# A change to a kernel

A Trainium2 kernel in raw Bass. Each change is traced through the code before it is run; then its result is given, and at the end why.

## The reference

~~~python
import numpy as np
import jax
import jax.numpy as jnp
def _softmax(x, axis=-1):
    return jax.nn.softmax(x, axis=axis)
def _gelu(x):
    return jax.nn.gelu(x, approximate=True)
def _silu(x):
    return jax.nn.silu(x)
def _sigmoid(x):
    return jax.nn.sigmoid(x)
def _layernorm(x, axis=-1, eps=1e-05):
    m = jnp.mean(x, axis=axis, keepdims=True)
    v = jnp.var(x, axis=axis, keepdims=True)
    return (x - m) / jnp.sqrt(v + eps)
def _scatter_add(tgt, idx, src, axis=0):
    return tgt.at[idx].add(src)
def _segment_sum(src, seg, n):
    return jax.ops.segment_sum(src, seg, n)
kernel_name = 'mk_macaron_d1_jaxref_r8_adf06d'
def setup_inputs(seed: int=0):
    np.random.seed(seed)
    _w = jnp.asarray
    def _L0_attn_setup():
        import jax, jax.numpy as jnp
        import numpy as np
        HIDDEN = 256
        NUM_HEADS = 16
        NUM_KV_HEADS = 4
        HEAD_DIM = 128
        ROPE_BASE = 10000.0
        def apply_rope(x):
            B, H, S, D = x.shape
            half = D // 2
            inv_freq = 1.0 / ROPE_BASE ** (jnp.arange(half, dtype=jnp.float32) / half)
            ang = jnp.arange(S, dtype=jnp.float32)[:, None] * inv_freq[None, :]
            cos = jnp.cos(ang).astype(x.dtype)
            sin = jnp.sin(ang).astype(x.dtype)
            x1, x2 = (x[..., :half], x[..., half:])
            return jnp.concatenate([x1 * cos - x2 * sin, x1 * sin + x2 * cos], axis=-1)
        key = jax.random.key(seed)
        ks = jax.random.split(key, 6)
        B, S = (2, 256)
        sd = 1.0 / np.sqrt(HIDDEN)
        x = jax.random.normal(ks[0], (B, S, HIDDEN), dtype=jnp.float32)
        wq = jax.random.normal(ks[1], (NUM_HEADS * HEAD_DIM, HIDDEN), dtype=jnp.float32) * sd
        wk = jax.random.normal(ks[2], (NUM_KV_HEADS * HEAD_DIM, HIDDEN), dtype=jnp.float32) * sd
        wv = jax.random.normal(ks[3], (NUM_KV_HEADS * HEAD_DIM, HIDDEN), dtype=jnp.float32) * sd
        wo = jax.random.normal(ks[4], (HIDDEN, NUM_HEADS * HEAD_DIM), dtype=jnp.float32) * sd
        key_weights = jnp.ones((NUM_HEADS,), dtype=jnp.float32)
        return {'x': x, 'wq': wq, 'wk': wk, 'wv': wv, 'wo': wo, 'key_weights': key_weights}
    _L0_attn_in = _L0_attn_setup()
    def _L0_ffn_setup():
        import jax, jax.numpy as jnp
        import numpy as np
        TOP_K = 2
        EPS = 1e-06
        key = jax.random.key(seed)
        ks = jax.random.split(key, 5)
        B, S, D, E = (4, 256, 256, 8)
        sd = 1.0 / np.sqrt(D)
        return {'x': jax.random.normal(ks[0], (B, S, D), jnp.float32), 'router_w': jax.random.normal(ks[1], (D, E), jnp.float32) * sd, 'router_b': jnp.zeros((E,), jnp.float32), 'expert_w': jax.random.normal(ks[2], (E, D, D), jnp.float32) * sd, 'expert_b': jnp.zeros((E, D), jnp.float32), 'proj_w': jax.random.normal(ks[3], (D, D), jnp.float32) * sd, 'proj_b': jnp.zeros((D,), jnp.float32), 'norm_w': jnp.ones((D,), jnp.float32)}
    _L0_ffn_in = _L0_ffn_setup()
    _d = {'L0_attn_x': _L0_attn_in['x'], 'L0_attn_wq': _L0_attn_in['wq'], 'L0_attn_wk': _L0_attn_in['wk'], 'L0_attn_wv': _L0_attn_in['wv'], 'L0_attn_wo': _L0_attn_in['wo'], 'L0_attn_key_weights': _L0_attn_in['key_weights'], 'L0_ffn_router_w': _L0_ffn_in['router_w'], 'L0_ffn_router_b': _L0_ffn_in['router_b'], 'L0_ffn_expert_w': _L0_ffn_in['expert_w'], 'L0_ffn_expert_b': _L0_ffn_in['expert_b'], 'L0_ffn_proj_w': _L0_ffn_in['proj_w'], 'L0_ffn_proj_b': _L0_ffn_in['proj_b'], 'L0_ffn_norm_w': _L0_ffn_in['norm_w']}
    _x0 = _d['L0_attn_x']
    _d['L0_attn_x'] = jax.random.normal(jax.random.fold_in(jax.random.key(seed), 1), (4, 512, 256), dtype=_x0.dtype)
    del _x0
    return _d
def reference(L0_attn_x, L0_attn_wq, L0_attn_wk, L0_attn_wv, L0_attn_wo, L0_attn_key_weights, L0_ffn_router_w, L0_ffn_router_b, L0_ffn_expert_w, L0_ffn_expert_b, L0_ffn_proj_w, L0_ffn_proj_b, L0_ffn_norm_w):
    def _L0_attn_ref(x, wq, wk, wv, wo, key_weights):
        import jax, jax.numpy as jnp
        import numpy as np
        HIDDEN = 256
        NUM_HEADS = 16
        NUM_KV_HEADS = 4
        HEAD_DIM = 128
        ROPE_BASE = 10000.0
        def apply_rope(x):
            B, H, S, D = x.shape
            half = D // 2
            inv_freq = 1.0 / ROPE_BASE ** (jnp.arange(half, dtype=jnp.float32) / half)
            ang = jnp.arange(S, dtype=jnp.float32)[:, None] * inv_freq[None, :]
            cos = jnp.cos(ang).astype(x.dtype)
            sin = jnp.sin(ang).astype(x.dtype)
            x1, x2 = (x[..., :half], x[..., half:])
            return jnp.concatenate([x1 * cos - x2 * sin, x1 * sin + x2 * cos], axis=-1)
        B, S, _ = x.shape
        g = NUM_HEADS // NUM_KV_HEADS
        scale = HEAD_DIM ** (-0.5)
        q = (x @ wq.T).reshape(B, S, NUM_HEADS, HEAD_DIM).transpose(0, 2, 1, 3)
        k = (x @ wk.T).reshape(B, S, NUM_KV_HEADS, HEAD_DIM).transpose(0, 2, 1, 3)
        v = (x @ wv.T).reshape(B, S, NUM_KV_HEADS, HEAD_DIM).transpose(0, 2, 1, 3)
        q = apply_rope(q)
        k = apply_rope(k)
        k = jnp.repeat(k, g, axis=1)
        v = jnp.repeat(v, g, axis=1)
        k = k * key_weights[None, :, None, None]
        scores = jnp.einsum('bhqd,bhkd->bhqk', q, k) * scale
        causal = jnp.triu(jnp.ones((S, S), dtype=bool), k=1)
        scores = jnp.where(causal, -jnp.inf, scores)
        attn = jax.nn.softmax(scores, axis=-1)
        out = jnp.einsum('bhqk,bhkd->bhqd', attn, v)
        out = out.transpose(0, 2, 1, 3).reshape(B, S, NUM_HEADS * HEAD_DIM)
        return out @ wo.T
    def _L0_ffn_ref(x, router_w, router_b, expert_w, expert_b, proj_w, proj_b, norm_w):
        import jax, jax.numpy as jnp
        import numpy as np
        TOP_K = 2
        EPS = 1e-06
        B, S, D = x.shape
        E = router_b.shape[0]
        logits = jnp.einsum('bsd,de->bse', x, router_w) + router_b
        topk_vals, topk_idx = jax.lax.top_k(logits, TOP_K)
        topk_w = jax.nn.softmax(topk_vals, axis=-1)
        full_w = jnp.sum(jax.nn.one_hot(topk_idx, E, dtype=x.dtype) * topk_w[..., None], axis=-2)
        xf = x.reshape(-1, D)
        h = jnp.einsum('td,edf->etf', xf, expert_w) + expert_b[:, None, :]
        expert_out = jax.nn.silu(h)
        combined = jnp.einsum('etf,te->tf', expert_out, full_w.reshape(-1, E)).reshape(B, S, D)
        out = jnp.einsum('bsd,df->bsf', combined, proj_w) + proj_b
        y = x + out
        rms = jnp.sqrt(jnp.mean(y * y, axis=-1, keepdims=True) + EPS)
        return norm_w * (y / rms)
    x = L0_attn_x
    x = x + 0.5 * _L0_ffn_ref(_layernorm(x, axis=-1), L0_ffn_router_w, L0_ffn_router_b, L0_ffn_expert_w, L0_ffn_expert_b, L0_ffn_proj_w, L0_ffn_proj_b, L0_ffn_norm_w)
    x = x + _L0_attn_ref(_layernorm(x, axis=-1), L0_attn_wq, L0_attn_wk, L0_attn_wv, L0_attn_wo, L0_attn_key_weights)
    x = x + 0.5 * _L0_ffn_ref(_layernorm(x, axis=-1), L0_ffn_router_w, L0_ffn_router_b, L0_ffn_expert_w, L0_ffn_expert_b, L0_ffn_proj_w, L0_ffn_proj_b, L0_ffn_norm_w)
    return x
_drawn_inputs = setup_inputs
def setup_inputs(seed=0):
    import zlib
    import numpy as np
    out = dict(_drawn_inputs(seed))
    spreads = {'L0_attn_key_weights': (1.0, 0.2),
     'L0_ffn_router_b': (0.0, 0.1),
     'L0_ffn_expert_b': (0.0, 0.271),
     'L0_ffn_proj_b': (0.0, 0.1),
     'L0_ffn_norm_w': (1.0, 0.2)}
    factors = {}
    for name, (base, spread) in spreads.items():
        noise = np.random.default_rng([zlib.crc32(name.encode()), seed]).standard_normal(out[name].shape)
        drawn = base * np.exp(spread * noise) if base else spread * noise
        out[name] = jnp.asarray(drawn.astype(out[name].dtype))
    for name, factor in factors.items():
        out[name] = (out[name] * factor).astype(out[name].dtype)
    return out
~~~

## The kernel

This version passes the check below. Parts that the changes do not touch are left out, as marked.

~~~python
from contextlib import ExitStack
import numpy as np
import concourse.bass as bass
from concourse import mybir
F32 = mybir.dt.float32
F32R = mybir.dt.float32r
U32 = mybir.dt.uint32
ALU = mybir.AluOpType
ACT = mybir.ActivationFunctionType
P = 128
D = 256
C = D // P
BATCH, SEQ = 4, 512
# ... lines 14 to 16 left out
HEADS, KV, HD = 16, 4, 128
G = HEADS // KV
# ... lines 19 to 23 left out
GW = C * QKV + G * D
COLS = C * E + C * D + E * C
ROWS = 2 * D + 2 * E + HEADS
# ... lines 27 to 34 left out
def ffn_phase(nc, tag, d, shared, step_sems, passed, first, split, out):
    x, ident, z, zh, zl, e_raw, wa_hi, wa_lo, cosT, sinT, ga, gb, gc, vT = shared
    raw_done, vt_done, wb_in, swap_in = step_sems
    with ExitStack() as ctx:
# ... lines 39 to 52 left out
        rows = sb("rows", [P, ROWS])
# ... lines 54 to 103 left out
        RING = len(ex_ps)
# ... lines 105 to 111 left out
        LAST = BATCH - 1
# ... lines 113 to 117 left out
        def _(sp):
# ... lines 119 to 135 left out
            for e in range(E):
                if first:
                    sp.dma_start(e_raw[:, e, :], d["expert_w"][e]).then_inc(e_in[e], 16)
                if e == 1:
                    sp.dma_start(rows[:], d["rows"].partition_broadcast(P)).then_inc(rows_in, 16)
# ... lines 141 to 174 left out
        def _(pool):
# ... lines 176 to 183 left out
            def residual(j):
                if first or not (isinstance(j, int) and j == 0):
                    pool.wait_ge(z_done, BT * (j - J0) + BT)
                pool.tensor_tensor(zres[:, bass.ds((j % 2) * BT, BT), :], z[:],
                                   p_bias.unsqueeze(1).to_broadcast([P, BT, D]), ALU.add).then_inc(zres_done, 1)
# ... lines 189 to 198 left out
            def add_rows(i):
                pool.wait_ge(xn_done, BT * i + BT)
                xb = x[:, bass.ds(i * BT, BT), :]
                pool.tensor_tensor(xb, xb, y[:], ALU.add).then_inc(x_done, 1)
            def body(i, prev, more):
# ... lines 204 to 209 left out
                for j, e in enumerate(SUMS if more else SUMS[:2]):
                    for f in range(C):
# ... lines 212 to 218 left out
                        pool.tensor_tensor(acc[:, f, :], acc[:, f, :], u_ring[n % 4][:], ALU.add).then_inc(acc_done, 1)
# ... lines 220 to 223 left out
                if not more:
                    for f in range(C):
                        e3, e4 = (u_ring[(C * e + f) % 4] for e in (3, 4))
                        pool.wait_ge(mult_done, MULT0 + C * E * i + C * 4 + f + 1)
                        pool.tensor_tensor(e4[:], e4[:], e3[:], ALU.add).then_inc(acc_done, 1)
                    for f in range(C):
# ... lines 230 to 232 left out
                        pool.tensor_tensor(e4[:], e4[:], last5[:, f, :], ALU.add).then_inc(acc_done, 1)
# ... lines 234 to 248 left out
        def _(dve):
            dve.sem_inc(mult_done, MULT0)
            def norm_stats(j):
# ... lines 252 to 260 left out
                dve.tensor_scalar(ve[:], mv[:, :, 1], LN_EPS, None, ALU.add).then_inc(ln_var, 1)
            def norm_rows(j):
# ... lines 263 to 268 left out
                for t in range(BT):
                    dve.tensor_scalar(z[:, t, :], x[:, bass.ds(b * BT + t, 1), :], mv[:, t, 0:1], rs[:, t:t + 1],
                                      ALU.subtract, ALU.mult).then_inc(z_done, 1)
            def z_rest(j):
                for c in range(C):
                    dve.wait_ge(zhi_done, C * (j - J0) + c + 1)
                    to = bass.ds(block_of(j) * SEQ, SEQ)
                    dve.tensor_tensor(zl[:, c, to], t_ps[c][:], zh[:, c, to].bitcast(F32), ALU.subtract).then_inc(zlo_done, 1)
            def gating(j):
# ... lines 278 to 280 left out
                dve.tensor_tensor(l0[:], lp[:, :, E:2 * E], r_bias.unsqueeze(1).to_broadcast([P, BT, E]),
                                  ALU.add).then_inc(gate, 1)
                dve.wait_ge(gate, g + 1)
                dve.tensor_tensor(lg[:], lp[:, :, 0:E], l0[:], ALU.add).then_inc(gate, 1)
# ... lines 285 to 288 left out
                dve.tensor_tensor(gap[:].unsqueeze(2), top[:, :, 0:1], top[:, :, 1:2], ALU.subtract).then_inc(gap_done, 1)
# ... lines 290 to 298 left out
                dve.tensor_scalar(w0[:], th[:], 0.5, 0.5, ALU.mult, ALU.add).then_inc(gate, 1)
                dve.tensor_scalar(w1[:], th[:], -0.5, 0.5, ALU.mult, ALU.add).then_inc(gate, 1)
# ... lines 301 to 304 left out
                dve.tensor_tensor(full[:], oh0[:], oh1[:], ALU.add).then_inc(gate, 1)
# ... lines 306 to 309 left out
                dve.tensor_tensor(fw[:, :, E:2 * E], full[:], full_hi[:].bitcast(F32), ALU.subtract).then_inc(fw_done, 1)
            def expert_rest(e):
                dve.wait_ge(e_hi_done, e + 1)
                dve.tensor_tensor(e_lo[:, e, :], e_raw[:, e, :], e_hi[:, e, :].bitcast(F32), ALU.subtract).then_inc(e_lo_done, 1)
            def sum_rest(i):
                for f in range(C):
                    dve.wait_ge(chi_done, C * i + f + 1)
                    dve.tensor_tensor(cl[:, f, :], acc[:, f, :], ch[:, f, :].bitcast(F32), ALU.subtract).then_inc(clo_done, 1)
            def add_sixth(f):
                e6, e7 = s_ring[(C * 6 + f) % 4], s_ring[(C * 7 + f) % 4]
                dve.wait_ge(mult_done, MULT0 + C * E * LAST + C * 7 + f + 1)
                dve.tensor_tensor(e7[:], e7[:], e6[:], ALU.add).then_inc(pair_done, 1)
            def add_middle(f):
# ... lines 323 to 325 left out
                dve.tensor_tensor(e7[:], e7[:], u_ring[(C * 4 + f) % 4][:], ALU.add).then_inc(pair_done, 1)
            def last_rest():
                for f in range(C):
                    dve.wait_ge(chi_done, C * BATCH + f + 1)
                    dve.tensor_tensor(cl_last[:, f, :], s_ring[(C * 7 + f) % 4][:], ch_last[:, f, :].bitcast(F32),
                                      ALU.subtract).then_inc(clo_done, 1)
            def add_last_residual(t):
# ... lines 333 to 336 left out
                dve.tensor_tensor(y[:, t, :], ex_ps[t][:, 0:D], zres[:, (LAST % 2) * BT + t, :], ALU.add).then_inc(yadd_done, 1)
            def add_residual(i, u):
# ... lines 339 to 342 left out
                dve.tensor_tensor(y[:, 2 * u:2 * u + 2, :], w_ps[u][:].rearrange("p (t d) -> p t d", t=2),
                                  zres[:, bass.ds((i % 2) * BT + 2 * u, 2), :], ALU.add).then_inc(yadd_done, 1)
            def mean_square(i):
                dve.wait_ge(sq_done, BT * i + BT)
                dve.tensor_scalar(ms[:], ss[:], 1.0 / D, RMS_EPS, ALU.mult, ALU.add).then_inc(rms, 1)
# ... lines 348 to 352 left out
            def group_rest(i, half):
                part = slice(half * GW // 2, (half + 1) * GW // 2)
                dve.wait_ge(a_hi_done, 2 * i + half + 1)
                dve.tensor_tensor(a_lo[:, part], a_raw[:, part], a_hi[:, part].bitcast(F32), ALU.subtract).then_inc(a_lo_done, 1)
            def body(i, prev, more):
# ... lines 358 to 371 left out
                for e in range(E):
# ... lines 373 to 393 left out
                    if e == 0 and not prev:
# ... lines 395 to 397 left out
                        dve.tensor_tensor(p_lo[:], p_raw, p_hi[:].bitcast(F32), ALU.subtract).then_inc(p_split, 1)
# ... lines 399 to 404 left out
                    if more and e in (5, 7):
                        dve.wait_ge(mult_done, MULT0 + C * E * i + C * e + C)
                        for f in range(C):
                            even, odd = u_ring[(C * (e - 1) + f) % 4], u_ring[(C * e + f) % 4]
                            dve.tensor_tensor(odd[:], odd[:], even[:], ALU.add).then_inc(pair_done, 1)
# ... lines 410 to 426 left out
            dve.tensor_tensor(r_hl[:, :, E:2 * E], r_raw, r_hl[:, :, 0:E].bitcast(F32), ALU.subtract).then_inc(r_split, 1)
# ... lines 428 to 455 left out
            for u in range(2):
                half = slice(2 * u, 2 * u + 2)
                dve.wait_ge(sq_done, BT * LAST + 2 * u + 2)
                dve.tensor_scalar(ms[:, half], ss[:, half], 1.0 / D, RMS_EPS, ALU.mult, ALU.add).then_inc(rms, 1)
            if first:
                z_rest(BATCH + 1)
            for u in range(2):
# ... lines 463 to 467 left out
                xb = x[:, LAST * BT + 2 * u:LAST * BT + 2 * u + 2, :]
                dve.tensor_tensor(xb, xb, y[:, 2 * u:2 * u + 2, :], ALU.add).then_inc(x_done, 1)
        @block.scalar
        def _(act):
            act.sem_inc(silu_done, SILU0)
            def z_lead(j):
                for c in range(C):
                    act.wait_ge(tz_done, C * (j - J0) + c + 1)
                    act.activation(zh[:, c, bass.ds(block_of(j) * SEQ, SEQ)], t_ps[c][:], ACT.Copy).then_inc(zhi_done, 1)
            def logits_out(j):
                act.wait_ge(rout_done, j + 1)
                act.activation(rT[:], t_ps[0][0:2 * E, :], ACT.Copy).then_inc(rT_done, 1)
# ... lines 480 to 482 left out
            def weights_out(j):
                act.wait_ge(tw_done, j + 1)
                act.activation(wT[:], t_ps[0][0:2 * E, :], ACT.Copy).then_inc(wT_done, 1)
            def expert_lead(e):
                if first:
                    act.wait_ge(e_in[e], 16)
                act.activation(e_hi[:, e, :], e_raw[:, e, :], ACT.Copy).then_inc(e_hi_done, 1)
# ... lines 490 to 496 left out
            def sum_lead(i):
                for f in range(C):
                    act.wait_ge(acc_done, ACC * i + (C if isinstance(i, int) and i == LAST else ACC - C) + f + 1)
                    act.activation(ch[:, f, :], acc[:, f, :], ACT.Copy).then_inc(chi_done, 1)
            def last_lead():
                for f in range(C):
                    act.wait_ge(pair_done, PAIRS * LAST + 2 * f + 2)
                    act.activation(ch_last[:, f, :], s_ring[(C * 7 + f) % 4][:], ACT.Copy).then_inc(chi_done, 1)
            def squares(i):
                for t in range(BT):
                    act.wait_ge(yadd_done, 2 * i + (t if isinstance(i, int) and i == LAST else t // 2) + 1)
                    act.activation(sq[:, t, :], y[:, t, :], ACT.Square, accum_out=ss[:, t:t + 1]).then_inc(sq_done, 1)
            def group_lead(i, half):
# ... lines 510 to 513 left out
                part = slice(half * GW // 2, (half + 1) * GW // 2)
                act.activation(a_hi[:, part], a_raw[:, part], ACT.Copy).then_inc(a_hi_done, 1)
            def step_out(k):
                act.wait_ge(ex_done, C * E * BATCH + k + 1)
                if k < NR:
                    if k == 0:
                        act.wait_ge(a_lo_done, C * KV)
                    act.activation(raw[k], step_ps[k][:], ACT.Copy).then_inc(raw_done, 1)
                else:
                    act.activation(vT[:], step_ps[k][:], ACT.Copy).then_inc(vt_done, 1)
            def body(i, prev, more):
# ... lines 525 to 536 left out
                else:
# ... lines 538 to 544 left out
                    act.activation(p_hi[:], p_raw, ACT.Copy).then_inc(e_hi_done, 1)
# ... lines 546 to 579 left out
        def _(pe):
# ... lines 581 to 606 left out
            def expert(i, e, chunks=range(C)):
                if isinstance(i, int) and i == 0:
                    pe.wait_ge(e_lo_done, e + 1)
                for f in chunks:
                    n = C * e + f
                    pe.wait_ge(silu_done, C * E * i + n + 1)
                    bank = ex_ps[n % RING][:]
# ... lines 614 to 628 left out
            def project(i):
                pe.wait_ge(clo_done, C * i + C)
                for u in range(2):
                    for t in range(2):
                        tok = slice((2 * u + t) * P, (2 * u + t + 1) * P)
# ... lines 634 to 639 left out
            def project_first():
                pe.wait_ge(clo_done, C * LAST + C)
                for t in range(BT):
                    pe.wait_ge(silu_done, C * E * BATCH + t + 1)
                    tok, o = slice(t * P, (t + 1) * P), ex_ps[t][:, 0:D]
# ... lines 645 to 648 left out
            def project_rest():
                for f in range(C):
                    pe.wait_ge(clo_done, C * BATCH + f + 1)
                    for t in range(BT):
                        tok, o = slice(t * P, (t + 1) * P), ex_ps[t][:, 0:D]
# ... lines 654 to 732 left out
def attention_phase(nc, d, shared, step_sems, passed, split):
    x, ident, z, zh, zl, _, wa_hi, wa_lo, cosT, sinT, ga, gb, gc, vT = shared
    raw_done, vt_done, wb_in, swap_in = step_sems
    wb, raw, swap = step_buffers(ga, gb, gc)
    with ExitStack() as ctx:
# ... lines 738 to 743 left out
        STEPS = KV * BATCH
# ... lines 745 to 747 left out
        FILL = (((0, 0, 4 * P),), ((1, 0, 3 * P), (3, 3 * P, P)), ((2, 0, 2 * P),))
        NF = len(FILL)
# ... lines 750 to 754 left out
        wo = [sb(f"wo{n}", [P, G, D], F32R) for n in range(2)]
        rot = [sb(f"rot{n}", [P, SEQ]) for n in range(2)]
        kh, kl = sb("kh", [P, 2, SEQ], F32R), sb("kl", [P, 2, SEQ], F32R)
        qh, ql = sb("qh", [P, G, SEQ], F32R), sb("ql", [P, G, SEQ], F32R)
        vh, vl = sb("vh", [P, BT, HD], F32R), sb("vl", [P, BT, HD], F32R)
        sm = [sb(f"sm{n}", [P, TRI]) for n in range(2)]
        pr = [sb(f"pr{n}", [P, TRI]) for n in range(2)]
        low, tot, inv = ([sb(f"{n}{k}", [P, BT]) for k in range(2)] for n in ("low", "tot", "inv"))
# ... lines 763 to 768 stand in the diff
        o_ps = ps("o", [P, SEQ])
        PLACE = {3: (0, 0), 2: (1, 0), 0: (1, 3 * P), 1: (2, 0)}
        mask_in, wa_in, wo_in = (sem(n) for n in ("mask_in", "wa_in", "wo_in"))
        ln_stats, ln_aggr, ln_var, rstd_done, z_done = (sem(n) for n in ("ln_stats", "ln_aggr", "ln_var", "rstd_done", "z_done"))
# ... lines 773 to 776 left out
        ex_done, hi_done, lo_done, oh_done, ol_done = (sem(n) for n in ("ex_done", "hi_done", "lo_done", "oh_done", "ol_done"))
        mx_done, inv_done, nm_done, xu_done = (sem(n) for n in ("mx_done", "inv_done", "nm_done", "xu_done"))
        sin_done, sum_done, ql_done, early = (sem(n) for n in ("sin_done", "sum_done", "ql_done", "early"))
        NORMS = ((0, BATCH - 2, pj), (1, BATCH - 1, pj), (2, 0, sc[:2]))
        EARLY = 3
        WA0 = 32
        LO0 = 2
        OL0 = 1
        K, Q0, V, Q1, VT, Q2, Q3 = range(7)
        BANK = {K: 0, Q0: 1, V: 0, Q1: 1, VT: 0, Q2: 1, Q3: 1}
        OUT_BANK = (1, 0)
# ... lines 788 to 791 left out
        TAIL = BASE + FULL * (STEPS - 3)
        def proj_fill(t, k):
            if isinstance(t, int) and t == 0:
                return BEFORE
            if k in (K, Q0):
                if isinstance(t, int) and t < 3:
                    return 1 + k if t == 1 else BEFORE + 5 + k
                return BASE + FULL * (t - 3) + 7 + k
            if isinstance(t, int) and t == 1:
                return BEFORE + 1 + [Q1, V, Q2, Q3, None, None, VT].index(k)
            if isinstance(t, int) and t == STEPS - 1 and k == VT:
                return TAIL + FULL - 2
            return BASE + FULL * (t - 2) + 1 + NEXT.index(k)
        def out_fill(s, u):
            if isinstance(s, int) and s >= STEPS - 2:
                return TAIL + FULL - 2 + 2 * (s - (STEPS - 2)) + u + 1
# ... lines 808 to 810 left out
        def _(sp):
# ... lines 812 to 815 left out
            def load_wo(g):
                for n in range(2):
                    sp.dma_start(wo[n][:].rearrange("p h n -> p (h n)").bitcast(F32),
# ... lines 819 to 841 left out
            last = BATCH * (KV - 1)
# ... lines 843 to 847 left out
        def _(pool):
            def rest(s, r):
                pool.wait_ge(qh_done, NR * s + r + 1)
                to, lead = ((kl, kh) if r == 0 else (ql, qh))
                k = bass.ds(s % 2, 1) if r == 0 else slice(r - 1, r)
                pool.tensor_tensor(to[:, k, :], rot[r % 2][:].unsqueeze(1), lead[:, k, :].bitcast(F32),
                                   ALU.subtract).then_inc(ql_done, 1)
            def rotate(s, r):
# ... lines 856 to 864 left out
                if isinstance(s, int) and s == 0 and r == EARLY:
                    pool.wait_ge(qh_done, EARLY)
                pool.tensor_tensor(rot[r % 2][:], rot[r % 2][:], swap[r], ALU.add).then_inc(sum_done, 1)
# ... lines 868 to 870 left out
            def rope(s):
                rotate(s, 0)
                for r in range(1, NR):
                    rest(s, r - 1)
# ... lines 875 to 880 left out
            for r in range(EARLY + 1, NR):
                rest(0, r - 1)
# ... lines 883 to 885 left out
            with pool.Fori(1, STEPS) as s:
                rest(s - 1, NR - 1)
                rope(s)
            rest(STEPS - 1, NR - 1)
            rstd(2)
        @block.vector
        def _(dve):
            dve.sem_inc(wa_in, WA0)
            dve.sem_inc(lo_done, LO0)
            dve.sem_inc(ol_done, OL0)
            def norm_stats(k, b, banks):
                if k == 2:
                    dve.wait_ge(xu_done, 2 * (STEPS - BATCH + b + 1))
# ... lines 899 to 904 left out
                dve.tensor_scalar(ve[:, k], mv[:, k, :, 1], LN_EPS, None, ALU.add).then_inc(ln_var, 1)
            def norm_rows(k, b, banks):
# ... lines 907 to 909 left out
                for t in range(BT):
                    dve.tensor_scalar(z[:, t, :], x[:, b * BT + t, :], mv[:, k, t, 0:1], rs[:, k, t:t + 1],
                                      ALU.subtract, ALU.mult).then_inc(z_done, 1)
            def z_rest(k, b, banks):
                for c in range(C):
                    dve.wait_ge(zhi_done, C * k + c + 1)
                    to = slice(b * SEQ, (b + 1) * SEQ)
                    dve.tensor_tensor(zl[:, c, to], banks[c][:], zh[:, c, to].bitcast(F32), ALU.subtract).then_inc(zlo_done, 1)
            def mask_min(n, h):
                for k, i in enumerate(QT):
                    bank, col = PLACE[i]
                    if k == 0 and not (isinstance(n, int) and n < 2):
                        dve.wait_ge(ex_done, BT * (n - 1)).then_inc(passed, 1)
                    if col == 0:
                        dve.wait_ge(sc_ready, 3 * n + bank + 1).then_inc(passed, 1)
                    w = (i + 1) * P
                    dve.tensor_tensor_reduce(out=sm[h % 2][:, OFF[i]:OFF[i] + w], in0=sc[bank][:, col:col + w],
                                             in1=mask[:, SEQ - w:SEQ], scale=1.0, scalar=3e38, op0=ALU.add, op1=ALU.min,
# ... lines 928 to 932 left out
                for i in range(BT):
                    a = pr[h % 2][:, OFF[i]:OFF[i] + (i + 1) * P]
                    dve.tensor_scalar(a, a, inv[h % 2][:, i:i + 1], None, ALU.mult).then_inc(nm_done, 1)
            def prob_rest(n, h, k):
                dve.wait_ge(hi_done, NF * n + k + 1)
# ... lines 938 to 955 stand in the diff
                    h1, h2 = (h + 1) % G, (h + 2) % G
                    more1, more2 = not last or h + 1 < G, not last or h + 2 < G
                    if more2:
                        mask_min(n + 2, h2)
# ... lines 960 to 962 left out
                    if first and h < 2:
                        norm_rows(*NORMS[h])
                    if last and h == 2:
                        norm_rows(*NORMS[2])
# ... lines 967 to 978 stand in the diff
                        prob_rest(n + 1, h1, 2)
                    if first and h < 2:
                        z_rest(*NORMS[h])
                    if last and h == 2:
# ... lines 983 to 986 left out
            def early_sum(r):
# ... lines 988 to 990 left out
                dve.tensor_tensor(rot[r % 2][:], rot[r % 2][:], swap[r], ALU.add).then_inc(sum_done, 1)
            def early_rest(r):
                to, lead = (kl[:, 0, :], kh[:, 0, :]) if r == 0 else (ql[:, r - 1, :], qh[:, r - 1, :])
                dve.wait_ge(qh_done, r + 1)
                dve.tensor_tensor(to, rot[r % 2][:], lead.bitcast(F32), ALU.subtract).then_inc(ql_done, 1)
# ... lines 996 to 1013 left out
            normalise(1, 1)
            prob_rest(0, 0, 2)
            value_rest(0)
            step(0, True, False)
# ... lines 1018 to 1024 stand in the diff
                for c in range(C):
                    act.wait_ge(tz_done, C * k + c + 1)
                    act.activation(zh[:, c, b * SEQ:(b + 1) * SEQ], banks[c][:], ACT.Copy).then_inc(zhi_done, 1)
            def raw_out(s, r):
                if not (isinstance(s, int) and s == 0):
                    act.wait_ge(sum_done, NR * (s - 1) + r + 1)
                act.wait_ge(pj_ready, proj_fill(s, QFILL[r]))
                act.activation(raw[r], pj[BANK[QFILL[r]]][:], ACT.Copy).then_inc(raw_done, 1)
            def rotated_lead(s, r):
                act.wait_ge(sum_done, NR * s + r + 1)
                to = kh[:, bass.ds(s % 2, 1), :] if r == 0 else qh[:, r - 1:r, :]
                act.activation(to, rot[r % 2][:].unsqueeze(1), ACT.Copy).then_inc(qh_done, 1)
            def value_out(s):
                act.wait_ge(pj_ready, proj_fill(s, V))
                act.activation(vT[:], pj[BANK[V]][:], ACT.Copy).then_inc(vt_done, 1)
            def value_lead(s):
                act.wait_ge(pj_ready, proj_fill(s, VT))
                act.activation(vh[:].rearrange("p t d -> p (t d)"), pj[BANK[VT]][:], ACT.Copy).then_inc(vh_done, 1)
            def exps(n, h, tiles=QT):
                for i in tiles:
                    k = QT.index(i)
                    act.wait_ge(mx_done, BT * n + k + 1)
                    if k == 0 and not (isinstance(n, int) and n < 2):
                        act.wait_ge(pt_ready, NF * (n - 1))
                    cols = slice(OFF[i], OFF[i] + (i + 1) * P)
                    act.activation(pr[h % 2][:, cols], sm[h % 2][:, cols], ACT.Exp, bias=low[h % 2][:, i:i + 1],
                                   scale=-1.0, accum_out=tot[h % 2][:, i:i + 1]).then_inc(ex_done, 1)
            def prob_lead(n, h, k):
# ... lines 1053 to 1061 stand in the diff
                    h1, h2 = (h + 1) % G, (h + 2) % G
                    more1, more2 = ahead or h + 1 < G, ahead or h + 2 < G
                    if more2:
                        exps(n + 2, h2, QT[:1])
                    if more1:
# ... lines 1067 to 1071 left out
                    if h == 0 and ahead:
# ... lines 1073 to 1076 left out
                    if h in (1, 2) and ahead:
                        raw_out(s + 1, h + 2)
                    if h == G - 1 and ahead == 2:
                        raw_out(s + 2, 0)
                        raw_out(s + 2, 1)
                    if h == 0 and ahead:
# ... lines 1083 to 1089 stand in the diff
                        prob_lead(n + 1, h1, 2)
                    if h > 0 and ahead:
                        rotated_lead(s + 1, h + 1)
                    if first and h < 2:
                        z_lead(*NORMS[h])
                    if first and h == 0:
                        rotated_lead(s + 1, 1)
                    if not ahead and h == 2:
# ... lines 1098 to 1114 left out
            with act.Fori(1, STEPS - 2) as s:
                step(s, False, 2)
            step(STEPS - 2, False, 1)
            step(STEPS - 1, False, 0)
        @block.tensor
        def _(pe):
            def transpose_z(k, b, banks):
# ... lines 1122 to 1126 left out
                if k == 2:
                    pe.wait_ge(mx_done, BT * G * STEPS)
# ... lines 1129 to 1132 left out
            def project(s, fill, col):
                b = bass.ds((s % BATCH) * SEQ, SEQ)
                (hi, lo), col = (wa, col) if col < 2 * HD else (wb, col - 2 * HD)
                w = slice(col, col + HD)
                bank = pj[BANK[fill]][:]
                for c in range(C):
                    pe.matmul(bank, hi[:, c, w], zh[:, c, b], start=(c == 0), stop=False)
                    pe.matmul(bank, hi[:, c, w], zl[:, c, b], start=False, stop=False)
                    r = pe.matmul(bank, lo[:, c, w], zh[:, c, b], start=False, stop=(c == C - 1))
                r.then_inc(pj_ready, 1)
            def key(t):
                pe.wait_ge(wa_in, 32 * (t // BATCH) + WA0)
                if isinstance(t, int) and t == 2:
                    pe.wait_ge(vt_done, 2)
                elif not isinstance(t, int) or t > 2:
                    pe.wait_ge(xu_done, 2 * (t - 3) + 2)
                project(t, K, 0)
            def query(t, h):
                if h == 0 and not (isinstance(t, int) and t == 1):
# ... lines 1152 to 1154 left out
                if h == 2 and not (isinstance(t, int) and t < 2):
                    pe.wait_ge(xu_done, 2 * (t - 2) + 1)
                elif h > 0:
                    pe.wait_ge(raw_done, NR * t + h + 1)
                project(t, (Q0, Q1, Q2, Q3)[h], (h + 1) * HD)
            def value(t):
                pe.wait_ge(vl_done, t)
                project(t, V, (G + 1) * HD)
            def value_T(t, after_key):
# ... lines 1164 to 1166 left out
                elif t > 0:
                    pe.wait_ge(xu_done, 2 * (t - 2) + 2)
                for k in range(BT):
                    r = pe.transpose(pj[BANK[VT]][:, k * P:(k + 1) * P], vT[:, k * P:(k + 1) * P], ident[:])
                r.then_inc(pj_ready, 1)
            def scores(n, s, h):
                pe.wait_ge(ql_done, NR * s + h + 2)
                key_row = bass.ds(s % 2, 1)
                for i in QT:
                    bank, col = PLACE[i]
                    if col == 0 and not (isinstance(n, int) and n == 0):
                        pe.wait_ge(mx_done, BT * (n - 1) + (1, 3, 4)[bank])
                    w = (i + 1) * P
                    o, q = sc[bank][:, col:col + w], slice(i * P, (i + 1) * P)
# ... lines 1181 to 1186 left out
            def transpose_p(n, h, fills):
                for k in fills:
                    if k == 0:
                        pe.wait_ge(nm_done, BT * n + BT)
                    pe.wait_ge(lo_done, NF * n + k + 1)
                    for kt, col, _ in FILL[k]:
                        for i in range(kt, BT):
                            r = pe.transpose(pt[(NF * h + k) % 2][:, col + (i - kt) * P:col + (i - kt + 1) * P],
                                             pr[h % 2][:, OFF[i] + kt * P:OFF[i] + (kt + 1) * P], ident[:])
                    r.then_inc(pt_ready, 1)
            def weigh(n, s, h):
                pe.wait_ge(ol_done, n + 1)
                if h == 0:
                    pe.wait_ge(vl_done, s + 1)
                for k in range(NF):
                    pe.wait_ge(lo_done, LO0 + NF * n + k + 1)
                    for kt, col, w in FILL[k]:
                        o = o_ps[:, kt * P:SEQ]
                        a = slice(FCOL[k] + col, FCOL[k] + col + w)
                        end = k == NF - 1
                        pe.matmul(o, vh[:, kt, :], pth[h % 2][:, a], start=(kt == 0), stop=False)
# ... lines 1208 to 1219 stand in the diff
                        else:
                            pe.wait_ge(vl_done, STEPS)
                    elif u == 0:
                        pe.wait_ge(raw_done, NR * (s + 2) + 3)
                    else:
# ... lines 1225 to 1235 stand in the diff
                    n = G * s + h
                    h1, h2 = (h + 1) % G, (h + 2) % G
                    more1, more2 = ahead or h + 1 < G, ahead or h + 2 < G
                    if more2:
                        scores(n + 2, s if h + 2 < G else s + 1, h2)
                    if more1:
                        transpose_p(n + 1, h1, (0, 1))
                    if h == 0:
                        if ahead:
# ... lines 1245 to 1251 stand in the diff
                        query(s + 1, h + 1)
                    elif ahead == 2:
# ... lines 1254 to 1261 stand in the diff
                        transpose_p(n + 1, h1, (2,))
                    if first and h < 2:
                        transpose_z(*NORMS[h])
                    if not ahead and h == 2:
# ... lines 1266 to 1271 left out
            transpose_p(0, 0, range(NF))
            step(0, True, 2)
            with pe.Fori(1, STEPS - 2) as s:
                step(s, False, 2)
            step(STEPS - 2, False, 1)
            step(STEPS - 1, False, 0)
            output(STEPS - 1, range(G - 1, G))
def macaron_kernel(nc, d, out):
    with ExitStack() as ctx:
        shared = [ctx.enter_context(nc.sbuf_tensor(name, shape, dt)) for name, shape, dt in (
            ("x", [P, TILES, D], F32),
            ("ident", [P, P], F32),
            ("z", [P, BT, D], F32),
            ("zh", [P, C, TOKENS], F32R),
            ("zl", [P, C, TOKENS], F32R),
            ("e_raw", [P, E, C * D], F32),
# ... lines 1288 to 1292 left out
            ("gb", [P, GW], F32R),
            ("gc", [P, GW], F32R),
            ("vT", [P, SEQ], F32))]
        step_sems = [ctx.enter_context(nc.semaphore(n)) for n in
                     ("raw_done", "vt_done", "wb_in", *(f"swap_in{r}" for r in range(G + 1)))]
# ... lines 1298 to 1321 left out
def kernel(**inputs):
# ... lines 1323 to 1325 left out
    wq, wk, wv, wo = (a[f"L0_attn_{n}"] for n in ("wq", "wk", "wv", "wo"))
    groups = []
    for g in range(KV):
        rows = np.concatenate([wk[g * HD:(g + 1) * HD], wq[g * G * HD:(g + 1) * G * HD], wv[g * HD:(g + 1) * HD]])
        qkv = rows.T.reshape(C, P, QKV).transpose(1, 0, 2).reshape(P, C * QKV)
        og = wo[:, g * G * HD:(g + 1) * G * HD].T.reshape(G, HD, D).transpose(1, 0, 2).reshape(P, G * D)
        groups.append(np.concatenate([qkv, og], axis=1))
    arrays = {
        "x": a["L0_attn_x"].reshape(TOKENS, D),
# ... lines 1335 to 1350 left out
~~~

## The check

Each version is built for the chip and then run in the instruction-level simulator with its race detector on. The run must end, and the outputs must be finite and agree with the reference within bounds. A version can fail by a data race, a semaphore race, a deadlock, NaN or inf, wrong values, a read of memory that it has not written, or a refusal by the build. The simulator fills memory that was never written with NaN and refuses most reads of bytes that still belong to an earlier tile. The race detector takes semaphore waits and drains, with what follows from them, as order. Queue order serves between TensorE's matmuls and transposes, except in the row-tile case below; on another engine it does not order a compute instruction's write after an earlier compute instruction's read, whatever the distance. It also counts as data races, when nothing orders them, two engines on one PSUM bank and 32-partition quadrant, reads included; two matmuls from different row tiles of one tiling mode into one bank and quadrant; and two Pool instructions in which different Q7 cores both read or both write the same 16 partitions, the cores being counted from each operand's start partition. A wait on an engine's compute instruction covers its earlier compute instructions. Most reads of SBUF or PSUM bytes last written under another tensor's name are refused, padding included.

## Change 1, to the kernel above

~~~diff
--- before.py
+++ after.py
@@ -763,6 +763,10 @@
         pth = [sb(f"pth{n}", [P, TRI], F32R) for n in range(2)]
         ptl = [sb(f"ptl{n}", [P, TRI], F32R) for n in range(2)]
         oh, ol = sb("oh", [P, G, SEQ], F32R), sb("ol", [P, G, SEQ], F32R)
+        def out_parts(s, h):
+            if isinstance(s, int) and s == STEPS - 1 and h == 0:
+                return gb[:, 0:SEQ], gb[:, SEQ:2 * SEQ]
+            return oh[:, h, :], ol[:, h, :]
         pj = [ps(f"pj{n}", [P, SEQ]) for n in range(2)]
         sc = [ps(f"sc{n}", [P, SEQ]) for n in range(3)]
         pt = [ps(f"pt{n}", [P, SEQ]) for n in range(2)]
@@ -938,18 +942,22 @@
                 cols = slice(FCOL[k], FCOL[k] + FLEN[k])
                 dve.tensor_tensor(ptl[h % 2][:, cols], pt[(NF * h + k) % 2][:, 0:FLEN[k]], pth[h % 2][:, cols].bitcast(F32),
                                   ALU.subtract).then_inc(lo_done, 1)
-            def out_rest(n, h):
+            def out_rest(n, s, h):
+                lead, rest = out_parts(s, h)
                 dve.wait_ge(oh_done, n + 1)
-                dve.tensor_tensor(ol[:, h, :], o_ps[:], oh[:, h, :].bitcast(F32), ALU.subtract).then_inc(ol_done, 1)
+                dve.tensor_tensor(rest, o_ps[:], lead.bitcast(F32), ALU.subtract).then_inc(ol_done, 1)
             def value_rest(s):
                 dve.wait_ge(vh_done, s + 1)
                 dve.tensor_tensor(vl[:].rearrange("p t d -> p (t d)"), pj[BANK[VT]][:],
                                   vh[:].rearrange("p t d -> p (t d)").bitcast(F32), ALU.subtract).then_inc(vl_done, 1)
-            def add_output(s, part=0):
-                for u in range(2):
+            def add_output(s, halves=(0, 1), part=0):
+                for u in halves:
                     dve.wait_ge(pj_ready, out_fill(s, u) + 2 * part)
                     xb = x[:, bass.ds((s % BATCH) * BT + 2 * u, 2), :]
-                    dve.tensor_tensor(xb, pj[OUT_BANK[u]][:].rearrange("p (t d) -> p t d", t=2), xb, ALU.add).then_inc(xu_done, 1)
+                    rows = pt[u] if part else pj[OUT_BANK[u]]
+                    if part:
+                        dve.wait_ge(xu_done, 2 * s + u + 1)
+                    dve.tensor_tensor(xb, rows[:].rearrange("p (t d) -> p t d", t=2), xb, ALU.add).then_inc(xu_done, 1)
             def step(s, first, last):
                 for h in range(G):
                     n = G * s + h
@@ -967,12 +975,16 @@
                     if more2:
                         normalise(n + 2, h2)
                     if h == 0 and not first:
-                        add_output(s - 1)
-                    if last and h == 0:
+                        add_output(s - 1, (0,) if last else (0, 1))
+                    if h == 1 and last:
+                        add_output(s - 1, (1,))
+                    if last and h == 1:
                         norm_stats(*NORMS[2])
                     if h == G - 1 and last:
-                        add_output(s)
-                    out_rest(n, h)
+                        add_output(s, (0,))
+                    out_rest(n, s, h)
+                    if h == G - 1 and last:
+                        add_output(s, (1,))
                     if h == G - 1 and not last:
                         value_rest(s + 1)
                     if more1:
@@ -1018,7 +1030,7 @@
             with dve.Fori(1, STEPS - 1) as s:
                 step(s, False, False)
             step(STEPS - 1, False, True)
-            add_output(STEPS - 1, 1)
+            add_output(STEPS - 1, part=1)
         @block.scalar
         def _(act):
             def z_lead(k, b, banks):
@@ -1053,9 +1065,9 @@
                 act.wait_ge(pt_ready, NF * n + k + 1)
                 cols = slice(FCOL[k], FCOL[k] + FLEN[k])
                 act.activation(pth[h % 2][:, cols], pt[(NF * h + k) % 2][:, 0:FLEN[k]], ACT.Copy).then_inc(hi_done, 1)
-            def out_lead(n, h):
+            def out_lead(n, s, h):
                 act.wait_ge(o_ready, n + 1)
-                act.activation(oh[:, h, :], o_ps[:], ACT.Copy).then_inc(oh_done, 1)
+                act.activation(out_parts(s, h)[0], o_ps[:], ACT.Copy).then_inc(oh_done, 1)
             def step(s, first, ahead):
                 for h in range(G):
                     n = G * s + h
@@ -1083,7 +1095,7 @@
                         rotated_lead(s + 1, 0)
                     if h == 0 and ahead and not first:
                         rotated_lead(s + 1, 1)
-                    out_lead(n, h)
+                    out_lead(n, s, h)
                     if h == G - 1 and ahead:
                         value_lead(s + 1)
                     if more1:
@@ -1208,12 +1220,15 @@
                         pe.matmul(o, vh[:, kt, :], ptl[h % 2][:, a], start=False, stop=False)
                         r = pe.matmul(o, vl[:, kt, :], pth[h % 2][:, a], start=False, stop=end)
                 r.then_inc(o_ready, 1)
-            def output(s, heads=range(G)):
+            def output(s, heads=range(G), halves=(0, 1)):
                 pe.wait_ge(wo_in, 32 * (s // BATCH) + 32)
                 pe.wait_ge(ol_done, OL0 + G * s + heads[-1] + 1)
-                for u in range(2):
-                    if isinstance(s, int) and s == STEPS - 1:
-                        pe.wait_ge(xu_done, 2 * (s if heads[0] else s - 1) + u + 1)
+                for u in halves:
+                    bank = pt[u] if heads[0] else pj[OUT_BANK[u]]
+                    if heads[0]:
+                        pe.wait_ge(lo_done, LO0 + NF * G * STEPS)
+                    elif isinstance(s, int) and s == STEPS - 1:
+                        pe.wait_ge(xu_done, 2 * (s - 1) + u + 1)
                     elif isinstance(s, int) and s == STEPS - 2:
                         if u == 0:
                             pe.wait_ge(raw_done, NR * STEPS)
@@ -1225,11 +1240,12 @@
                         pe.wait_ge(vt_done, s + 3)
                     for t in range(2):
                         tok = slice((2 * u + t) * P, (2 * u + t + 1) * P)
-                        o = pj[OUT_BANK[u]][:, t * D:(t + 1) * D]
+                        o = bank[:, t * D:(t + 1) * D]
                         for h in heads:
-                            pe.matmul(o, oh[:, h, tok], wo[0][:, h, :], start=(h == heads[0]), stop=False)
-                            pe.matmul(o, oh[:, h, tok], wo[1][:, h, :], start=False, stop=False)
-                            r = pe.matmul(o, ol[:, h, tok], wo[0][:, h, :], start=False, stop=(h == heads[-1]))
+                            hi, lo = out_parts(s, h)
+                            pe.matmul(o, hi[:, tok], wo[0][:, h, :], start=(h == heads[0]), stop=False)
+                            pe.matmul(o, hi[:, tok], wo[1][:, h, :], start=False, stop=False)
+                            r = pe.matmul(o, lo[:, tok], wo[0][:, h, :], start=False, stop=(h == heads[-1]))
                     r.then_inc(pj_ready, 1)
             def step(s, first, ahead):
                 for h in range(G):
@@ -1245,7 +1261,9 @@
                             query(s + 1, 1)
                             value(s + 1)
                         if not first:
-                            output(s - 1)
+                            output(s - 1, halves=(0, 1) if ahead else (0,))
+                    elif h == 1 and not ahead:
+                        output(s - 1, halves=(1,))
                     elif h < G - 1 and ahead:
                         if first:
                             pe.wait_ge(zlo_done, C * h)
@@ -1254,8 +1272,10 @@
                         key(s + 2)
                         query(s + 2, 0)
                     elif h == G - 1 and not ahead:
-                        output(s, range(G - 1))
+                        output(s, range(G - 1), (0,))
                     weigh(n, s, h)
+                    if h == G - 1 and not ahead:
+                        output(s, range(G - 1), (1,))
                     if h == G - 1 and ahead:
                         value_T(s + 1, ahead == 2)
                     if more1:
~~~

### Trace

1. The hunks in diff order.
- `out_parts(s, h)`: returns `gb[:, 0:SEQ]`, `gb[:, SEQ:2*SEQ]` for integer s = 15 and h = 0, otherwise `oh`, `ol`.
- DVE `out_rest`: takes s and uses that pair; touches `o_ps`, `oh_done`, `ol_done`.
- DVE `add_output`: gains `halves`; with `part` it reads `pt[u]` and waits on `xu_done`.
- DVE `step`: in the last step output 14 is split over h = 0 and 1, `norm_stats(2)` moves to h = 1, and output 15 is split around `out_rest`.
- The tail call becomes `part=1` by name.
- ACT `out_lead`: takes s and writes `out_parts(s, h)[0]`.
- PE `output`: gains `halves`; the head-3 part goes to `pt[u]` after a `lo_done` wait.
- PE matmuls: use the `out_parts` operands.
- PE `step`: output 14 half 1 moves to h = 1, and output 15 half 1 goes after `weigh`.

2. Shapes and legality. STEPS = 16, G = 4, SEQ = 512. With QKV = (G+2)·128 = 768, GW = 2·768 + 4·256 = 2560, so columns 0:1024 of `gb` exist. `gb` is F32R like `oh` and `ol`. Both results are [P, 512], and `hi[:, tok]` is [P, 128] as before. `bank` and `rows` are PSUM tensors of [P, 512], one bank each. `range(G-1, G)[0]` is 3, hence true; `range(G)` and `range(G-1)` start at 0. A Fori s is not an integer, so it takes `oh`/`ol`. No illegal operand arises.

3. Who still uses `gb` when n = 60 writes it? The body of `step_buffers` is left out; `wb, raw, swap` all come from `ga, gb, gc`.
- If it holds `raw`, the last writes are the ACT `raw_out(15, r)` calls in steps 13 and 14, read by the Pool rotation and by the swap DMAs.
- ACT runs `rotated_lead(15, 4)` at h = 3 of step 14, with `act.wait_ge(sum_done, NR * s + r + 1)` = 80. Pool's sum reads `swap[r]`, so the count follows both the rotation's reads and the completed swap DMA.
- If it holds `swap`, the same wait covers it.
- If it holds `wb`, the last `project(15, Q3)` precedes `weigh(60)` on PE, and `out_lead` waits `o_ready` 61.
The ACT write to columns 0:512 therefore follows every printed consumer. The DVE write to 512:1024 waits `oh_done` 61 and inherits that order. Both views carry the name `gb`. No load into `gb` during step 15 is printed.

4. Why h = 0 alone needs a new home. `output(14, halves=(1,))` now runs on PE at h = 1, after `weigh(60)`, and reads `oh[:, 0]`, `ol[:, 0]` of step 14. `out_lead(60)` and `out_rest(60)` go to `gb`, so those stay intact. Could n = 61 overwrite `oh[:, 1]` too early? PE issues `output(14, (1,))` before `weigh(61)`, and `out_lead(61)` waits `o_ready` 62. A wait on a PE instruction covers earlier ones, so the reads are over. `out_rest(61)` follows through `oh_done` 62. Heads 2 and 3 come later still.

5. Are the `gb` operands ready when PE reads them? `output(15, range(3), ...)` waits `ol_done` ≥ 1+60+2+1 = 64, that is, the increments of `out_rest` 0 through 62. n = 60 is included, and its `oh_done` wait covers the leading part. The head-3 part waits 65, which is `out_rest(63)`.

6. `pj_ready` numbering. Step 14 makes query 1, value, output 13 twice, queries 2 and 3, VT: 7 = FULL−2 with FULL = 9. From TAIL+7 the order is 14.0 (h=0), 14.1 (h=1), 15.0 (h=3 before `weigh`), 15.1 (after it), then the two head-3 fills. `out_fill(14, u)` = TAIL+8+u, `out_fill(15, u)` = TAIL+10+u, and with part TAIL+12+u. Every count names its fill; PE alone makes these increments.

7. `pj` reuse. Output 14 half 0 into bank 1 waits `raw_done` 80, and half 1 into bank 0 waits `vl_done` 16, both before the fill. Output 15 waits `2 * (s - 1) + u + 1` = 29 and 30, the matching `add_output(14)` halves, with the same `OUT_BANK`. While DVE reads `pj[1]` for 15.0, PE fills `pj[0]`: different banks.

8. `pt` as the new output bank. The last transposes into it are those of n = 63. ACT reads it in `prob_lead`; DVE reads it after `hi_done` in `prob_rest`. All 64·3 fills give `lo_done` = 2+192 = 194, exactly `LO0 + NF * G * STEPS`. Hence both readers are finished. `NORMS[2]` uses `sc[:2]`, not `pt`. Within a bank the t = 0 group ends before t = 1 starts; the Trainium skill says the starting flag clears bits over the bank and not data, so columns 0:256 survive.

9. `x` in the tail. The PE wait that used to follow the first add is gone. DVE now waits `xu_done` 31 for u = 0 and 32 for u = 1 before the second add. Increments come in DVE order: 29, 30 for step 14, 31, 32 for 15, then 33, 34. Is queue order being relied on between the two in-place adds? The Trainium skill warns that the Vector drain does not make a read after a write safe, but these waits supply the order. The wait on 32 is met by 15.1 before any tail increment.

10. Can the new interleaving deadlock? At h = 1 DVE waits fill 14.1; PE places it before `weigh(61)` with waits already satisfiable by VT's reader and `out_rest(59)`. At h = 3 DVE waits 15.0, which needs `out_rest(62)` and `xu_done` 29, both earlier in DVE. `out_rest(63)` needs `weigh(63)`, directly after 15.0. Then 15.1 needs `xu_done` 30, made at h = 1. The tail needs `out_rest(63)`. No cycle appears.

11. `norm_stats(2)` at h = 1 waits `xu_done` 2·13 = 26 and reads block 0, last added by step 12. Output 14 touches block 2. Pool's `rstd(2)` follows its last `rest`, and `norm_rows(2)` stands at h = 2, later than the moved statistics. `transpose_z(2)` at h = 2 still follows `z_done`.

12. Forecast: pass. The riskiest access is the write of `gb` by ACT and DVE at n = 60; it is closed by `act.wait_ge(sum_done, NR * s + r + 1)` at 80 together with `o_ready`. The `pt` reuse is closed by `lo_done` 194. What remains open is only the unprinted layout and any unprinted load into `gb`.

Verdict before the run: it passes the check (chance of passing: 89 in 100).

### Result

The version passed the check.

## Why change 1 passed

A near version gave wrong values:

~~~text
output 0 (4, 512, 256): relative error 2.072e-02 (under 2e-2 is asked for); farthest at (2, 447, 248): -1.2861367464065552 for -0.37734103202819824
~~~

From that version to this one (the hunks that bear on the fault; 2 others are left out):

~~~diff
--- before.py
+++ after.py
@@ -764,4 +764,8 @@
         ptl = [sb(f"ptl{n}", [P, TRI], F32R) for n in range(2)]
         oh, ol = sb("oh", [P, G, SEQ], F32R), sb("ol", [P, G, SEQ], F32R)
+        def out_parts(s, h):
+            if isinstance(s, int) and s == STEPS - 1 and h == 0:
+                return gb[:, 0:SEQ], gb[:, SEQ:2 * SEQ]
+            return oh[:, h, :], ol[:, h, :]
         pj = [ps(f"pj{n}", [P, SEQ]) for n in range(2)]
         sc = [ps(f"sc{n}", [P, SEQ]) for n in range(3)]
@@ -939,7 +943,8 @@
                 dve.tensor_tensor(ptl[h % 2][:, cols], pt[(NF * h + k) % 2][:, 0:FLEN[k]], pth[h % 2][:, cols].bitcast(F32),
                                   ALU.subtract).then_inc(lo_done, 1)
-            def out_rest(n, h):
+            def out_rest(n, s, h):
+                lead, rest = out_parts(s, h)
                 dve.wait_ge(oh_done, n + 1)
-                dve.tensor_tensor(ol[:, h, :], o_ps[:], oh[:, h, :].bitcast(F32), ALU.subtract).then_inc(ol_done, 1)
+                dve.tensor_tensor(rest, o_ps[:], lead.bitcast(F32), ALU.subtract).then_inc(ol_done, 1)
             def value_rest(s):
                 dve.wait_ge(vh_done, s + 1)
@@ -1061,7 +1066,7 @@
                 cols = slice(FCOL[k], FCOL[k] + FLEN[k])
                 act.activation(pth[h % 2][:, cols], pt[(NF * h + k) % 2][:, 0:FLEN[k]], ACT.Copy).then_inc(hi_done, 1)
-            def out_lead(n, h):
+            def out_lead(n, s, h):
                 act.wait_ge(o_ready, n + 1)
-                act.activation(oh[:, h, :], o_ps[:], ACT.Copy).then_inc(oh_done, 1)
+                act.activation(out_parts(s, h)[0], o_ps[:], ACT.Copy).then_inc(oh_done, 1)
             def step(s, first, ahead):
                 for h in range(G):
@@ -1238,7 +1243,8 @@
                         o = bank[:, t * D:(t + 1) * D]
                         for h in heads:
-                            pe.matmul(o, oh[:, h, tok], wo[0][:, h, :], start=(h == heads[0]), stop=False)
-                            pe.matmul(o, oh[:, h, tok], wo[1][:, h, :], start=False, stop=False)
-                            r = pe.matmul(o, ol[:, h, tok], wo[0][:, h, :], start=False, stop=(h == heads[-1]))
+                            hi, lo = out_parts(s, h)
+                            pe.matmul(o, hi[:, tok], wo[0][:, h, :], start=(h == heads[0]), stop=False)
+                            pe.matmul(o, hi[:, tok], wo[1][:, h, :], start=False, stop=False)
+                            r = pe.matmul(o, lo[:, tok], wo[0][:, h, :], start=False, stop=(h == heads[-1]))
                     r.then_inc(pj_ready, 1)
             def step(s, first, ahead):
~~~

The riskiest point is the later read by `output(s - 1, halves=(1,))`, now at h = 1 of the last step, after `weigh(60)`. It needs head 0 of step 14. `return gb[:, 0:SEQ], gb[:, SEQ:2 * SEQ]` sends head 0 of step 15 elsewhere, so `oh[:, 0]` and `ol[:, 0]` still hold n = 56.

The near version wrote both back to `oh[:, h, :]` and `ol[:, h, :]`. There the overwrite comes first on every schedule. Before that output PE runs `transpose_p(62, ...)`, whose k = 1 waits `lo_done` 3·62+2 = 188. Less the initial 2, that is 186 increments, the last being `prob_rest(61, 1, 2)`, which DVE issues after `out_rest(60)`. So the read is ordered after the write: no race, but step 15's head 0 multiplied into step 14's output.

The message fits. Step 14 is batch 14 % 4 = 2, and half 1 is tokens 256 to 511; the farthest error is at (2, 447, 248). One head of 16 over 256 tokens likely explains why the error barely exceeds the bound. The deciding rule comes from the code: a buffer must keep its value until its last moved reader.

The trace in hindsight. Step 4 decided it: it saw that the later half needs `oh[:, 0]` and `ol[:, 0]` of step 14 intact, and that heads 1 to 3 are written only after PE's read. Recounted: `ol_done` 64 and 65, `lo_done` 194, `xu_done` 29 to 32, fills TAIL+8 to TAIL+13. Step 3 rested on the left-out body of `step_buffers` and on unprinted loads; the pass settles for the check that nothing conflicts in `gb`. Steps 2 and 6 used QKV = 768 and FULL = 9, whose lines are left out; the printed fills of a middle step do give nine. A run on the chip: not run.

To carry over. When part of a reader is moved past a later trip's write to the same buffer, check which head or slot that write replaces. If waits force the write first, the result is wrong values, with no race to report.
